# A change to a kernel

A Trainium2 kernel in raw Bass. Each change is traced through the code before it is run; then its result is given, and at the end why.

## The inputs

From the reference program:

~~~python
kernel_name = 'mk_gnn_preln_d4_gnn_r32_d20f0c'
~~~

The reference program's inputs, by name, type and shape:

~~~text
x: float32 [3125, 64]
src: int32 [53125]
dst: int32 [53125]
edge_attr_16: float32 [53125, 16]
edge_attr_64: float32 [53125, 64]
edge_attr_9: float32 [53125, 9]
edge_type_8: int32 [53125]
L0_gnn_W1: float32 [136, 64]
L0_gnn_b1: float32 [64]
L0_gnn_W2: float32 [64, 64]
L0_gnn_b2: float32 [64]
L1_gnn_W: float32 [64, 256]
L1_gnn_W_edge: float32 [16, 256]
L1_gnn_att_src: float32 [4, 64]
L1_gnn_att_dst: float32 [4, 64]
L1_gnn_att_edge: float32 [4, 64]
L1_gnn_bias: float32 [256]
L1_gnn_Wp: float32 [256, 64]
L1_gnn_bp: float32 [64]
L1_gnn_gamma: float32 [64]
L1_gnn_beta: float32 [64]
L2_gnn_W: float32 [64, 64]
L2_gnn_b: float32 [64]
L3_gnn_Wq: float32 [64, 128]
L3_gnn_Cqk: float32 [64, 9, 128]
L3_gnn_Cv: float32 [64, 9, 128]
L3_gnn_k_w1: float32 [64, 64]
L3_gnn_k_b1: float32 [64]
L3_gnn_k_w2: float32 [64, 128]
L3_gnn_k_b2: float32 [128]
L3_gnn_v_w1: float32 [64, 64]
L3_gnn_v_b1: float32 [64]
L3_gnn_v_w2: float32 [64, 128]
L3_gnn_v_b2: float32 [128]
L3_gnn_W_out: float32 [128, 64]
L3_gnn_W_self: float32 [64, 64]
L3_gnn_gamma: float32 [64]
L3_gnn_beta: float32 [64]
~~~

## The kernel

This version passes the check below. Parts that the changes do not touch are left out, as marked.

~~~python
from contextlib import ExitStack
import concourse.bass as bass
from concourse import mybir
F32 = mybir.dt.float32
BF16 = mybir.dt.bfloat16
I32 = mybir.dt.int32
ALU = mybir.AluOpType
ACT = mybir.ActivationFunctionType
AX = mybir.AxisListType
N = 3125
D = 64
E = 53125
PN = 125
NJ = N // PN
W = 128
NT = -(-E // (32 * W)) * 32
EP = NT * W
GT = 4
UG = 8
UT = GT * UG
NI = NT // UT
NW = N + W
# ... lines 23 to 51 left out
def build(nc, A, out):
    with ExitStack() as ctx:
# ... lines 54 to 69 left out
        psum = ctx.enter_context(nc.psum_tensor("psum", [128, 8 * 512], F32))
        bank = [psum[:, b * 512:(b + 1) * 512] for b in range(8)]
# ... lines 72 to 75 left out
        acc = sb("acc", [128, 3, NW])
# ... lines 77 to 109 left out
        with nc.Block() as block:
# ... lines 111 to 151 left out
            def _(dve):
                c = Chain(dve, c_dve)
                c.mark(dve.memset(acc[:], 0.0))
# ... lines 155 to 190 left out
        def transpose_steps(pe, s_t, s_free, src=H):
            for r, (j0, n) in enumerate(rounds(NJ, 4)):
# ... lines 193 to 197 left out
        def transposed_copy_steps(act, s_t, s_free, dst=HT):
            for r, (j0, n) in enumerate(rounds(NJ, 4)):
                act.wait_ge(s_t, r + 1)
                act.activation(dst[0:D, j0 * PN:(j0 + n) * PN], bank[r % 2][0:D, 0:n * PN], ACT.Copy).then_inc(s_free, 1)
        def gather_program(ga, pool, table, width, s_g, s_used, ring=UG, per=1):
            for g in range(NT // GT):
# ... lines 204 to 206 left out
                for t in range(GT):
                    o = ga[:, (k % ring) * GT + t, 0:width]
                    pool.indirect_dma_start(o, None, table, bass.IndirectOffsetOnAxis(
# ... lines 210 to 227 left out
        def bases_of(eng, i, k):
            _, values = nc.values_load_multi_w_load_instructions(
                base_i[0:1, bass.ds(i * UT + k * GT, GT)], engines=[eng.engine], min_val=0, max_val=N - 1,
                skip_runtime_bounds_check_because="a destination is a node")
            return values
        def window_loads(win, eng, i, k, table, width, s_w, s_used, s_step, tiles=range(GT), ring=UG):
            starts = bases_of(eng, i, k)
            wait(eng, s_used, i * UG + (k - ring + 1))
            eng.sem_inc(s_step, 1)
            for t in tiles:
                b = starts[t]
                eng.dma_start(win[:, (k % ring) * GT + t, 0:width], table[bass.ds(b, W), :]).then_inc(s_w[k % ring], 16)
        DR = 4
        def place_load(dl, eng, i, k, s_dl, s_oT, s_step):
            wait(eng, s_oT, i * UG + (k - DR + 1))
            eng.sem_inc(s_step, 1)
            cols = bass.ds((i * UG + k) * GT * W, GT * W)
# ... lines 245 to 248 left out
        def one_hot_ring_step(one, dve, i, k, s_one):
            dve.tensor_tensor(one[:, k * GT:(k + 1) * GT, :], iota_row[:].unsqueeze(1).to_broadcast([128, GT, 128]),
                              dloc[:, bass.ds(i * UT + k * GT, GT)].unsqueeze(2).to_broadcast([128, GT, 128]),
# ... lines 252 to 256 left out
        with nc.Block() as block:
# ... lines 258 to 262 left out
            def _(act):
                ln_std_step(act, n0_var, n0_std, 1)
                transposed_copy_steps(act, n0_t, n0_tc)
                for r, (j0, n) in enumerate(rounds(NJ, 4)):
# ... lines 267 to 270 left out
            def _(pe):
                pe.wait_ge(n0_dve, 8)
                transpose_steps(pe, n0_t, n0_tc)
                for r, (j0, n) in enumerate(rounds(NJ, 4)):
# ... lines 275 to 293 left out
        e0_sp, e0_one, e0_oT, e0_rel, e0_P, e0_pre, e0_ms, e0_S, e0_acc = [sem("e0_" + x) for x in
            ("sp", "one", "oT", "rel", "P", "pre", "ms", "S", "acc")]
# ... lines 296 to 306 left out
        with nc.Block() as block:
# ... lines 308 to 313 left out
            def _(sp):
                def body(i, k):
                    place_load(dl, sp, i, k, e0_dl, e0_oT, e0_sp)
                    cols = bass.ds((i * UG + k) * GT * W, GT * W)
# ... lines 318 to 326 left out
            def _(act):
                def messages(i, k):
# ... lines 329 to 334 left out
                    act.activation(edge_a[:, bass.ds(g * GT, GT), :], P[:, :, D:D + 4], ACT.Copy).then_inc(e0_ms, 1)
# ... lines 336 to 339 left out
            def _(pe):
                def sums(i, k):
                    g = i * UG + k
                    pe.wait_ge(e0_ms, g * 3 + 3)
                    wait(pe, e0_acc, (g - 1) * GT)
                    for t in range(GT):
                        last = pe.matmul(bank[4 + k % 2][0:MS, t * 128:(t + 1) * 128], msg[:, k % 2, t, :], one[:, k * GT + t, :],
                                         start=True, stop=True)
                    last.then_inc(e0_S, 1)
                def body(i, k):
# ... lines 350 to 361 left out
                    if back(i, k, 2):
                        sums(*back(i, k, 2))
                each_group(pe, body)
                sums(NI - 1, UG - 2)
                sums(NI - 1, UG - 1)
            @block.vector
            def _(dve):
                def add_sums(i, k, starts):
                    g = i * UG + k
                    dve.wait_ge(e0_S, g + 1)
                    for t, b in enumerate(starts):
                        wait(dve, e0_acc, g * GT + t)
                        a = acc[0:MS, 0, bass.ds(b, W)]
                        dve.tensor_tensor(a, a, bank[4 + k % 2][0:MS, t * 128:(t + 1) * 128], ALU.add).then_inc(e0_acc, 1)
# ... lines 376 to 382 left out
                def body(i, k):
# ... lines 384 to 390 left out
                    old = back(i, k, 3)
                    if old:
                        starts = bases_of(dve, *old)
                    if before(i, k):
                        with_gathered(*before(i, k))
                    if old:
                        add_sums(*old, starts)
                each_group(dve, body)
                with_gathered(NI - 1, UG - 1)
                for k in range(UG - 3, UG):
                    add_sums(NI - 1, k, bases_of(dve, NI - 1, k))
        layer.close()
        m0_m, m0_dve, m0_f = [sem("m0_" + x) for x in ("m", "dve", "f")]
        with nc.Block() as block:
            @block.tensor
            def _(pe):
                for r, (j0, n) in enumerate(rounds(NJ, 4)):
                    if r >= 2:
                        pe.wait_ge(m0_f, r - 1)
                    for j in range(n):
                        last = pe.matmul(bank[r % 2][0:PN, j * 128:j * 128 + MS], acc[0:MS, 0, (j0 + j) * PN:(j0 + j + 1) * PN],
# ... lines 412 to 414 left out
            def _(dve):
                c = Chain(dve, m0_dve)
                c.link(dve.tensor_tensor(X[:], X[:], H[:], ALU.add))
                for r, (j0, n) in enumerate(rounds(NJ, 4)):
# ... lines 419 to 454 left out
            sems_of["bank"] = psum_bank
# ... lines 456 to 460 left out
        def softmax_dve_0(dve, S, c, c0, heads):
            R = heads * SG
            c.mark(dve.tensor_copy(dsth[:, 0:R].rearrange("p (h t) -> p h t", h=heads), rows_of(dst_f[:, bass.ds(c0, SG)], heads)))
            c.link(dve.tensor_copy(prow[:, 0:heads, 1:SG + 1], rows_of(pl[:, bass.ds(c0, SG)], heads)))
# ... lines 465 to 470 left out
            c.link(dve.tensor_tensor_scan(f1[0:R, :], pen[0:R, 0:128], S["bank"][0:R, 0:128], -BIG, ALU.add, ALU.max))
            dve.sem_inc(S["f1"], 1)
        def softmax_dve_2(dve, S, c, q, c0, heads):
            R = heads * SG
            dve.wait_ge(S["ml"], q + 1)
            c.link(dve.tensor_copy(crow[:, 0:heads, 1:SG + 1], S["bank"][0:1, 256:256 + R].rearrange("p (h t) -> p h t", h=heads)))
            c.link(dve.tensor_tensor_scan(flat(lrow, heads), flat(prow, heads), flat(crow, heads), -BIG, ALU.add, ALU.max))
            c.mark(dve.tensor_copy(crow[:, 0:heads, 0:1], lrow[:, 0:heads, SG:SG + 1]))
            c.link(dve.tensor_tensor(cshift[:, 0:heads, :], lrow[:, 0:heads, 0:SG], rows_of(ql[:, bass.ds(c0, SG)], heads), ALU.add))
# ... lines 480 to 483 left out
            c.link(dve.tensor_copy(ccol[0:R, :], S["bank"][0:R, 384:385]))
            c.link(dve.tensor_tensor_scan(f1[0:R, :], pen[0:R, 0:128], S["bank"][0:R, 0:128], ccol[0:R, 0:1], ALU.add, ALU.max))
# ... lines 486 to 496 left out
        def softmax_pe_0(pe, S, q, heads, scores=am):
# ... lines 498 to 626 left out
        WD = 4 * 64
# ... lines 628 to 645 left out
        HY = WD
        TW = HY + 4
        GW = TW + D
        T1 = dram("T1", [N, GW])
        ytab = acc[0:PN, 1:3, :].rearrange("p a n -> p (a n)")[:, 0:NJ * TW].rearrange("p (j f) -> p j f", f=TW)
# ... lines 651 to 655 left out
        with nc.Block() as block:
            @block.gpsimd
            def _(pool):
                pool.memset(acc[:, 0, :], 0.0).then_inc(n1_p, 1)
# ... lines 660 to 683 left out
            def _(dve):
# ... lines 685 to 699 left out
                c.link(dve.tensor_copy(ytab[:, :, HY:TW], asd[:, :, 0:4]))
# ... lines 701 to 715 left out
                for j in range(1, NJ, 2):
                    dve.wait_ge(n1_y, j + 1)
                    dve.tensor_copy(ytab[:, j, 0:HY], bank[j % 4][0:PN, 0:HY]).then_inc(n1_yo, 1)
                dve.wait_ge(n1_p, 2)
            @block.scalar
            def _(act):
                ln_std_step(act, n1_var, n1_std, 1)
                transposed_copy_steps(act, n1_t, n1_tc)
                for j in range(0, NJ, 2):
                    act.wait_ge(n1_y, j + 1)
                    act.activation(ytab[:, j, 0:HY], bank[j % 4][0:PN, 0:HY], ACT.Copy).then_inc(n1_ye, 1)
            @block.tensor
            def _(pe):
# ... lines 729 to 731 left out
                last.then_inc(n1_pw, 1)
                pe.wait_ge(n1_dve, 15)
                c = Chain(pe, n1_pp)
                for h in range(4):
                    P = slice(64 * (h % 2), 64 * (h % 2) + 64)
                    c.link(pe.matmul(bank[5][0:D, h * D:(h + 1) * D], wT[P, h // 2, :], wp[P, h // 2, :], start=True, stop=True))
                for g in range(2):
                    last = pe.matmul(bank[7][0:PN, 0:D], biasb[:, g, :], wp[:, g, :], start=(g == 0), stop=(g == 1))
                last.then_inc(n1_pw, 1)
                transpose_steps(pe, n1_t, n1_tc)
                pe.wait_ge(n1_tc, len(rounds(NJ, 4)))
                for j in range(NJ):
                    last = pe.matmul(bank[6][0:PN, j * 8:(j + 1) * 8], HT[:, j * PN:(j + 1) * PN],
                                     wsd[:].rearrange("k a h -> k (a h)"), start=True, stop=True)
                last.then_inc(n1_m, 1)
                pe.wait_ge(n1_dve, 17)
                for j in range(NJ):
                    if j >= 4:
                        pe.wait_ge(n1_ye if j % 2 == 0 else n1_yo, (j - 4) // 2 + 1)
                    pe.matmul(bank[j % 4][0:PN, 0:HY], HT[:, j * PN:(j + 1) * PN], ww0[:], start=True, stop=True).then_inc(n1_y, 1)
        layer.close()
        G = NT // GT
        HY = 4 * D
        TW = HY + 4
        CT = 32
        CG = CT // GT
# ... lines 758 to 764 stand in the diff
        e1_w = [sem(f"e1_w{k}") for k in range(UG)]
        e1_dl = [sem(f"e1_dl{k}") for k in range(DR)]
        e1_dr = [sem(f"e1_dr{k}") for k in range(2)]
        (e1_rows, e1_set, e1_oa, e1_one, e1_ta, e1_oT, e1_P, e1_c, e1_al, e1_T, e1_top, e1_r1, e1_x, e1_e, e1_f0, e1_sum, e1_r2,
         e1_rv, e1_rh, e1_ab, e1_B, e1_ex, e1_wy, e1_ms, e1_ml, e1_S, e1_spec, e1_fix, e1_fold, e1_lr, e1_exs, e1_hT, e1_own, e1_acc) = [
            sem("e1_" + x) for x in
            ("rows", "set", "oa", "one", "ta", "oT", "P", "c", "al", "T", "top", "r1", "x", "e", "f0", "sum", "r2",
             "rv", "rh", "ab", "B", "ex", "wy", "ms", "ml", "S", "spec", "fix", "fold", "lr", "exs", "hT", "own", "acc")]
        ga = tmp("ga1", [128, RA * GT, GW])
        gb = acc[:, 1:3, :].rearrange("p a n -> p (a n)")[:, 0:(RG - RA) * GT * GW].rearrange("p (t f) -> p t f", f=GW)
        win = tmp("win1", [128, UT, 24], BF16)
        one = HT_all[:, 0:OR * GT * 128].rearrange("p (t n) -> p t n", n=128)
        oneT = tmp("oneT1", [128, 2, GT * W], BF16)
        dl = tmp("dl1", [128, DR, GT * W], BF16)
        msg = HT_all[:, 1536:1536 + 2 * GT * (D + 4)].rearrange("p (a t f) -> p a t f", a=2, t=GT)
        last_i = tmp("last_i", [128, NT + 1], I32)
        meet = tmp("meet", [128, 3, NT + 1])
        spec = tmp("spec", [128, NT])
        pfirst = tmp("pfirst", [128, NT])
        rows_sg = tmp("rows_sg", [128, 2, 258])
        span = tmp("span", [128, NC])
        gaps = tmp("gaps", [128, 3, CT + 1])
        delta = tmp("delta", [128, CT])
        sel_h = tmp("sel_h", [128, 128])
        sel_o = tmp("sel_o", [128, D + 4])
        lr = tmp("lr", [128, 2, 128])
# ... lines 791 to 813 left out
        def rows_of_group(g, a, b):
            k = g % RG
            return ga[:, k * GT:(k + 1) * GT, a:b] if k < RA else gb[:, (k - RA) * GT:(k - RA + 1) * GT, a:b]
# ... lines 817 to 819 left out
        with nc.Block() as block:
            @block.gpsimd
            def _(pool):
                for g in range(G):
# ... lines 824 to 826 left out
                    for t in range(GT):
                        pool.indirect_dma_start(rows_of_group(g, 0, GW)[:, t, :], None, T1, bass.IndirectOffsetOnAxis(
                            ap=src_i[:, g * GT + t:g * GT + t + 1], axis=0)).then_inc(e1_g[g % RG], 16)
            @block.sync
            def _(sp):
# ... lines 832 to 838 left out
                for g in range(G):
# ... lines 840 to 843 left out
                    starts = bases_of(sp, g // UG, g % UG)
                    if g >= UG:
                        sp.wait_ge(e1_P, g - UG + 1)
                    for t in range(GT):
                        sp.dma_start(win[:, g % UG * GT + t, :], T1W[bass.ds(starts[t], W), :]).then_inc(e1_w[g % UG], 16)
# ... lines 849 to 851 left out
            def _(act):
                def places(g):
                    act.wait_ge(e1_dl[g % DR], (g // DR + 1) * 16)
                    if g >= 2:
                        act.wait_ge(e1_P, g - 1)
                    o = oneT[:, g % 2, :]
                    act.activation(o, dl[:, g % DR, :], ACT.Abs, bias=iota_p[:, 0:1], scale=-1.0).then_inc(e1_ta, 1)
                    act.wait_ge(e1_ta, g + 1)
                    act.activation(o, o, ACT.Relu, bias=ones_c[:, 0:1], scale=-1.0).then_inc(e1_oT, 1)
                def one_hots(g):
                    if g >= OR:
                        act.wait_ge(e1_S, g - OR + 1)
                    t0 = g % OR * GT
                    for t in range(GT):
                        act.activation(one[:, t0 + t, :], iota_row[:], ACT.Abs, bias=dloc[:, g * GT + t:g * GT + t + 1],
                                       scale=-1.0).then_inc(e1_oa, 1)
                    act.wait_ge(e1_oa, (g + 1) * GT)
                    o = one[:, t0:t0 + GT, :]
                    act.activation(o, o, ACT.Relu, bias=ones_c[:, 0:1], scale=-1.0).then_inc(e1_one, 1)
                def loop_weights(g):
                    c, t0 = g // CG, g % CG * GT
                    act.wait_ge(e1_ex, c + 1)
                    if g >= 2:
                        act.wait_ge(e1_S, g - 1)
                    act.activation(msg[:, g % 2, :, D:D + 4], hrow(ex1[:, c % 2, 1, :])[:, :, t0:t0 + GT].rearrange("p h t -> p t h"),
                                   ACT.Copy).then_inc(e1_ml, 1)
                def exponents(c):
                    act.wait_ge(e1_x, c + 1)
                    act.activation(wt, wt, ACT.Exp).then_inc(e1_e, 1)
                    act.activation(tiny[:, 2:3], tiny[:, 1:2], ACT.Exp).then_inc(e1_f0, 1)
                def back_on_edges(c):
                    act.wait_ge(e1_B, c + 1)
                    if c >= 2:
                        act.wait_ge(e1_ms, (c - 1) * CG)
                        act.wait_ge(e1_ml, (c - 1) * CG)
                    act.activation(ex1[:, c % 2].rearrange("p a r -> p (a r)"), lt[:, 256:512], ACT.Copy).then_inc(e1_ex, 1)
                def rows_out(c):
                    act.wait_ge(e1_T, c + 1)
                    if c:
# ... lines 891 to 909 stand in the diff
                    pe.wait_ge(e1_oT, g + 1)
                    pe.wait_ge(e1_w[g % UG], (g // UG + 1) * 64)
                    c, t0 = g // CG, g % CG * GT
                    if g % CG == 0 and c >= 2:
                        pe.wait_ge(e1_al, c - 1)
                    for t in range(GT):
                        for q in range(3):
                            last = pe.matmul(bank[c % 2][:, (t0 + t) * 8:(t0 + t + 1) * 8], oneT[:, g % 2, t * W:(t + 1) * W],
                                             win[:, g % UG * GT + t, q * 8:(q + 1) * 8], start=q == 0, stop=q == 2)
                    last.then_inc(e1_P, 1)
                def sums(g):
                    c = g // CG
                    pe.wait_ge(e1_ms, g + 1)
                    pe.wait_ge(e1_ml, g + 1)
                    pe.wait_ge(e1_one, g + 1)
                    if g >= 2:
                        pe.wait_ge(e1_acc, (g - 1) * GT)
                    for t in range(GT):
                        last = pe.matmul(bank[4 + g % 2][0:D + 4, t * 128:(t + 1) * 128], msg[:, g % 2, t, :],
                                         one[:, g % OR * GT + t, :], start=True, stop=True)
                    last.then_inc(e1_S, 1)
                    if g % CG == 0:
                        pe.wait_ge(e1_exs, c + 1)
                        if c >= 2:
                            pe.wait_ge(e1_fix, c - 1)
                    for t in range(GT):
                        at = g % CG * GT + t
                        last = pe.matmul(part_of(c), exs[:, c % 2, at::CT], rows_of_group(g, TW, GW)[:, t, :], start=at == 0, stop=at == CT - 1)
                    last.then_inc(e1_spec, 1)
                def logits_in_rows(c):
                    pe.wait_ge(e1_al, c + 1)
                    if c:
                        pe.wait_ge(e1_ex, c)
                    pe.transpose(lt[:, 0:128], lg[:, 0, :], ident[:])
                    pe.transpose(lt[:, 128:256], lg[:, 1, :], ident[:]).then_inc(e1_T, 1)
                def tops_in_rows(c):
                    pe.wait_ge(e1_top, c + 1)
                    pe.matmul(rb[:, 0:2 * CT], sel_h[:], diag[:].rearrange("p a t -> p (a t)"), start=True, stop=True).then_inc(e1_r1, 1)
                def sums_in_rows(c):
                    pe.wait_ge(e1_sum, c + 1)
                    pe.matmul(rb[:, 0:2 * CT], sel_h[:], diag[:].rearrange("p a t -> p (a t)"), start=True, stop=True).then_inc(e1_r2, 1)
                def carried_weights(c):
                    pe.wait_ge(e1_rv, c + 1)
                    pe.matmul(rb[0:D + 4, 128:130], sel_o[:], rv[:], start=True, stop=True).then_inc(e1_rh, 1)
                def weights_on_edges(c):
                    pe.wait_ge(e1_ab, c + 1)
                    pe.transpose(lt[:, 256:384], ab[:, 0, :], ident[:])
                    pe.transpose(lt[:, 384:512], ab[:, 1, :], ident[:]).then_inc(e1_B, 1)
                def turned(c):
                    pe.wait_ge(e1_fix, c)
                    pe.transpose(rb[0:D, 256:260], ratio[:], ident[0:4, 0:4]).then_inc(e1_fold, 1)
                def projected(c):
                    pe.wait_ge(e1_hT, c)
                    for h in range(4):
                        last = pe.matmul(rb[0:D, 264:265], ww0[:, h * D:(h + 1) * D], heldT[:, h:h + 1], start=h == 0, stop=h == 3)
                    last.then_inc(e1_own, 1)
                pe.wait_ge(e1_set, 3)
# ... lines 967 to 990 stand in the diff
                acc_n = [0]
                def constants():
                    dve.memset(last_i[:, 0:1], -2).then_inc(e1_set, 1)
                    k.mark(dve.memset(meet[:], 0.0))
                    k.mark(dve.memset(sel_o[:], 0.0))
                    k.mark(dve.memset(fwd[:, 0, CT:CT + 1], -BIG))
                    k.mark(dve.memset(fwd[:, 1, CT:CT + 1], 0.0))
                    k.mark(dve.memset(bwd[:, 0, CT:CT + 1], -BIG))
                    k.mark(dve.memset(bwd[:, 1, CT:CT + 1], 0.0))
                    k.mark(dve.memset(held[:], 0.0))
                    dve.memset(ones_c[:], 1.0).then_inc(e1_set, 1)
                    heads = ident[:].rearrange("p (h t) -> p h t", h=4)
                    k.mark(dve.tensor_reduce(delta[:], ident[:].rearrange("p (h t) -> p t h", h=4), AX.X, ALU.add))
                    k.link(dve.tensor_reduce(tiny[:, 0:4], heads, AX.X, ALU.add))
                    k.mark(dve.tensor_copy(sel_h[:].rearrange("p (h t) -> p h t", h=4), tiny[:, 0:4].unsqueeze(2).to_broadcast([128, 4, CT])))
                    for a in (0, D):
                        k.mark(dve.tensor_copy(sel_o[:, a:a + 4].unsqueeze(2), heads[:, :, 0:1]))
                    k.mark(dve.tensor_scalar(pfirst[:], first[:], -1.0, BIG, ALU.add, ALU.mult))
                    dve.wait_ge(e1_rows, 16)
                    k.mark(dve.tensor_tensor(meet[:, 0, 0:NT], last_i[:, 1:NT + 1], last_i[:, 0:NT], ALU.is_equal))
                    k.mark(dve.tensor_tensor(meet[:, 1, 0:NT], base_i[:], last_i[:, 0:NT], ALU.is_equal))
                    k.mark(dve.tensor_tensor(meet[:, 2, 0:NT - 1], base_i[:, 0:NT - 1], base_i[:, 1:NT], ALU.is_equal))
                    k.mark(dve.tensor_tensor(span[:], base_i[:, 0:NT:CT], last_i[:, CT:NT + 1:CT], ALU.is_equal))
                    ends = last_i[:, CT:NT + 1:CT].unsqueeze(2).to_broadcast([128, NC, CT])
                    k.link(dve.tensor_tensor(spec[:].rearrange("p (c t) -> p c t", c=NC), dst_i[:].rearrange("p (c t) -> p c t", c=NC),
                                             ends, ALU.is_equal))
                    dve.sem_inc(e1_set, 1)
                def logits(c):
# ... lines 1019 to 1027 left out
                    while g < (c + 1) * CG:
# ... lines 1029 to 1031 left out
                        y = ga[:, k0 * GT:(k0 + n) * GT, HY:HY + 4] if k0 < RA else gb[:, (k0 - RA) * GT:(k0 - RA + n) * GT, HY:HY + 4]
# ... lines 1033 to 1089 left out
                                                  ALU.mult, ALU.add))
                    k.mark(dve.tensor_tensor(edge[:, 0, :], fwd[:, 1, 0:CT], meet[:, 1, t0:t0 + CT], ALU.mult))
                    k.link(dve.tensor_tensor(edge[:, 1, :], bwd[:, 1, 1:CT + 1], meet[:, 1, t0 + 1:t0 + CT + 1], ALU.mult))
                    k.mark(dve.tensor_copy(tiny[:, 3:4], edge[:, 0, 0:1]))
                    dve.wait_ge(e1_c, k.n)
                    at_own_row()
                    k.link(dve.tensor_tensor_scan(scan[:, 0, :], same_of(c)[:, 0:128], top[:], ecol[:, 0:1], ALU.mult, ALU.add))
                    k.link(dve.tensor_tensor(ecol[:, 1:2], ecol[:, 1:2], scan[:, 0, 127:128], ALU.add))
                    k.link(dve.tensor_tensor_scan(full[:, ::-1], gap_of(c)[:, 128:0:-1], scan[:, 0, ::-1], ecol[:, 1:2], ALU.add, ALU.max))
                    k.link(dve.reciprocal(full[:], full[:]))
                    k.link(dve.tensor_tensor(ab, wt, full[:].unsqueeze(1).to_broadcast([128, 2, 128]), ALU.mult))
                    dve.sem_inc(e1_ab, 1)
                def carried(c):
                    t0 = c * CT
                    k.link(dve.tensor_tensor(tiny[:, 4:5], tiny[:, 3:4], bwd[:, 1, 0:1], ALU.add))
                    k.link(dve.reciprocal(tiny[:, 4:5], tiny[:, 4:5]))
                    k.mark(dve.scalar_tensor_tensor(rv[:, 0:1], tiny[:, 3:4], tiny[:, 4:5], meet[:, 1, t0:t0 + 1], ALU.mult, ALU.subtract))
                    k.link(dve.scalar_tensor_tensor(rv[:, 1:2], tiny[:, 3:4], tiny[:, 4:5], span[:, c:c + 1], ALU.mult, ALU.mult))
                    dve.sem_inc(e1_rv, 1)
                def ratios(c):
                    dve.wait_ge(e1_rh, c + 1)
                    k.link(dve.tensor_copy(rho[:, c % 2, :], rb[0:D + 4, 128:130]))
                def hold(c):
                    dve.wait_ge(e1_spec, c * CG)
                    k.link(dve.scalar_tensor_tensor(held[:], held[:], rho[0:4, (c - 1) % 2, 1:2], part_of(c - 1), ALU.mult, ALU.add))
                    k.link(dve.tensor_scalar(ratio[:], held[:], rho[0:4, c % 2, 0:1], None, ALU.mult))
                    dve.sem_inc(e1_fix, 1)
# ... lines 1117 to 1124 stand in the diff
                    k.mark(dve.tensor_tensor(a, a, rb[0:D, 264:265], ALU.add))
                    a = acc[D:D + 4, 0, bass.ds(start, 1)]
                    k.mark(dve.scalar_tensor_tensor(a, a, rho[D:D + 4, c % 2, 0:1], a, ALU.mult, ALU.add))
                    dve.wait_ge(e1_c, k.n)
                def weigh(g):
                    c, t0 = g // CG, g % CG * GT
                    dve.wait_ge(e1_ex, c + 1)
                    if g % CG == 0:
                        if c >= 2:
                            dve.wait_ge(e1_spec, (c - 1) * CG)
                        dve.tensor_tensor(hrow(exs[:, c % 2, :]), hrow(ex1[:, c % 2, 0, :]),
                                          spec[:, c * CT:(c + 1) * CT].unsqueeze(1).to_broadcast([128, 4, CT]), ALU.mult).then_inc(e1_exs, 1)
# ... lines 1137 to 1163 stand in the diff
                        tops(c)
                    if x % CG == 2 and soft:
                        highest(c)
                    if x % CG == 3 and soft:
                        sums_of_rows(c)
                    if x % CG == 4 and soft:
                        weights(c)
                    if x % CG == 5 and soft:
# ... lines 1172 to 1185 stand in the diff
        la = tmp("la", [PN, NJ, 4])
        yl = tmp("yl", [PN, 2, 4, D])
        m1_t, m1_dve, m1_la, m1_y, m1_act = [sem("m1_" + x) for x in ("t", "dve", "la", "y", "act")]
        m1_var, m1_std = sem("m1_var"), sem("m1_std")
        XC = tmp("m1_XC", [PN, NJ, D])
        yn = tmp("m1_yn", [PN, NJ, D])
        tab = tmp("m1_tab", [PN, NJ, 2 * D])
        ELU = 2 + 4 * len(rounds(NJ, 4))
        own = lambda j0, n: ytab[:, j0:j0 + n, 0:HY].rearrange("p j (h o) -> p j h o", h=4)
        with nc.Block() as block:
            @block.tensor
            def _(pe):
                for r, (j0, n) in enumerate(rounds(NJ, 4)):
                    if r >= 2:
                        pe.wait_ge(m1_la, r - 1)
                    for j in range(n):
                        last = pe.transpose(bank[r % 2][0:PN, j * 128:j * 128 + D + 4], acc[0:D + 4, 0, (j0 + j) * PN:(j0 + j + 1) * PN],
                                            ident[0:D + 4, 0:D + 4])
                    last.then_inc(m1_t, 1)
            @block.sync
            def _(sp):
                for r, (j0, n) in enumerate(rounds(NJ, 4)):
                    sp.dma_start(ytab[:, j0:j0 + n, :], T1.rearrange("(j p) f -> p j f", p=PN)[:, j0:j0 + n, 0:HY]).then_inc(m1_l[r], 16)
            @block.gpsimd
            def _(pool):
                for r, (j0, n) in enumerate(rounds(NJ, 4)):
                    pool.wait_ge(m1_la, r + 1)
                    pool.wait_ge(m1_l[r], 16)
                    y = own(j0, n)
                    pool.tensor_tensor(y, y, la[:, j0:j0 + n, :].unsqueeze(3).to_broadcast([PN, n, 4, D]), ALU.mult).then_inc(m1_y, 1)
            @block.vector
            def _(dve):
                c = Chain(dve, m1_dve)
                c.link(dve.tensor_scalar(st[:, 6, :], cnt[:], 0.0, None, ALU.is_equal))
                def with_loops(r):
                    j0, n = rounds(NJ, 4)[r]
                    dve.wait_ge(m1_y, r + 1)
                    c.link(dve.tensor_reduce(yl[:, r % 2, 0:n, :], own(j0, n).rearrange("p j h o -> p j o h"), AX.X, ALU.add))
                    c.link(dve.tensor_tensor(XC[:, j0:j0 + n, :], XC[:, j0:j0 + n, :], yl[:, r % 2, 0:n, :], ALU.add))
                for r, (j0, n) in enumerate(rounds(NJ, 4)):
# ... lines 1226 to 1265 left out
        with nc.Block() as block:
            @block.gpsimd
            def _(pool):
                pool.memset(w2kv[:], 0.0).then_inc(n2_z, 1)
                pool.memset(acc[:, 0, :], 0.0).then_inc(n2_z, 1)
# ... lines 1271 to 1315 left out
        e2_pad, e2_one, e2_S, e2_acc, e2_H, e2_h, e2_W, e2_v, e2_sp = [sem("e2_" + x) for x in
            ("pad", "one", "S", "acc", "H", "h", "W", "v", "sp")]
# ... lines 1318 to 1323 left out
        with nc.Block() as block:
# ... lines 1325 to 1328 left out
            def _(sp):
                def body(i, k):
# ... lines 1331 to 1333 left out
                    sp.dma_start(ef[0:D, k % ER, :], A["ea64"][:, bass.ds(g * GT * W, GT * W)]).then_inc(e2_e[k % ER], 16)
# ... lines 1335 to 1367 left out
            def _(act):
# ... lines 1369 to 1375 left out
                def store(i, k):
# ... lines 1377 to 1379 left out
                    act.dma_start(WKV[:, bass.ds(g * GT * 2 * F, GT * 2 * F)], wkvo[:, k % ER, :]).then_inc(e2_o[k % ER], 16)
# ... lines 1381 to 1384 left out
            def _(dve):
# ... lines 1386 to 1393 left out
                def add_sums(i, k):
                    g = i * UG + k
                    starts = bases_of(dve, i, k)
                    dve.wait_ge(e2_S, g + 1)
                    for t, b in enumerate(starts):
                        wait(dve, e2_acc, g * GT + t)
                        half = slice(t % 2 * D, t % 2 * D + D)
                        a = acc[half, 0, bass.ds(b, W)]
                        dve.tensor_tensor(a, a, bank[k % 2][half, t * 128:(t + 1) * 128], ALU.add).then_inc(e2_acc, 1)
                def body(i, k):
# ... lines 1404 to 1406 left out
                    if before(i, k):
                        add_sums(*before(i, k))
# ... lines 1409 to 1411 left out
                add_sums(NI - 1, UG - 1)
# ... lines 1413 to 1416 left out
        with nc.Block() as block:
            @block.tensor
            def _(pe):
                for r, (j0, n) in enumerate(rounds(NJ, 4)):
                    if r >= 2:
                        pe.wait_ge(m2_dve, r - 1)
                    for j in range(n):
                        cols = slice((j0 + j) * PN, (j0 + j + 1) * PN)
                        o = bank[r % 2][0:PN, j * D:(j + 1) * D]
                        pe.matmul(o, acc[:, 0, cols], w2t[:], start=True, stop=False)
# ... lines 1427 to 1429 left out
            def _(dve):
                c = Chain(dve, m2_dve)
                for r, (j0, n) in enumerate(rounds(NJ, 4)):
# ... lines 1433 to 1454 left out
        with nc.Block() as block:
# ... lines 1456 to 1476 left out
            def _(pool):
# ... lines 1478 to 1487 left out
                pool.memset(acc[:, 0:2, :], 0.0).then_inc(n3_p, 1)
# ... lines 1489 to 1497 left out
            def _(act):
                ln_std_step(act, n3_var, n3_std, 1)
                transposed_copy_steps(act, n3_t, n3_tc)
                for r, (j0, n) in enumerate(rounds(NJ, 4)):
# ... lines 1502 to 1505 left out
            def _(pe):
# ... lines 1507 to 1509 left out
                for r, (j0, n) in enumerate(rounds(NJ, 4)):
# ... lines 1511 to 1524 left out
        (e3_one, e3_oa, e3_oT, e3_ta, e3_X, e3_z, e3_Q, e3_q, e3_wq, e3_V, e3_ev, e3_s, e3_S, e3_acc, e3_M, e3_Mx, e3_i,
         e3_pad, e3_sp) = [sem("e3_" + x) for x in
            ("one", "oa", "oT", "ta", "X", "z", "Q", "q", "wq", "V", "ev", "s", "S", "acc", "M", "Mx", "i", "pad", "sp")]
# ... lines 1528 to 1530 left out
        SUMS = 8
# ... lines 1532 to 1546 left out
        oneT = acc[:, 2, 0:2 * GT * W].rearrange("p (a e) -> p a e", a=2)
        qs = acc[:, 2, 2 * GT * W:4 * GT * W].rearrange("p (a e) -> p a e", a=2)
        win = acc[:, 2, 4 * GT * W:4 * GT * W + WR * GT * F].rearrange("p (t f) -> p t f", f=F)
# ... lines 1550 to 1561 left out
        with nc.Block() as block:
            @block.gpsimd
            def _(pool):
# ... lines 1565 to 1571 left out
                for g in range(groups):
                    if g >= GR:
                        pool.wait_ge(e3_X, g - GR + 1)
                    for t in range(GT):
                        pool.indirect_dma_start(ga[:, (g % GR) * GT + t, :], None, XX, bass.IndirectOffsetOnAxis(
# ... lines 1577 to 1582 left out
            def _(sp):
                def weights_load(i, k):
# ... lines 1585 to 1589 left out
                    sp.dma_start(wkv[:, k % 2].rearrange("p t f -> p (t f)"),
                                 WKV[:, bass.ds(g * GT * 2 * F, GT * 2 * F)]).then_inc(e3_n[k % 2], 16)
                def body(i, k):
                    if lag(i, k, 0):
                        g = i * UG + k
                        cols = bass.ds(g * GT * W, GT * W)
# ... lines 1596 to 1608 left out
            def _(act):
# ... lines 1610 to 1614 left out
                def places(i, k):
                    g = i * UG + k
                    act.wait_ge(e3_dl[k % 2], i * (UG // 2 * 16) + (k // 2 + 1) * 16)
                    wait(act, e3_Q, g - 1)
                    o = oneT[:, k % 2, :]
                    act.activation(o, dl[:, k % 2, :], ACT.Abs, bias=iota_p[:, 0:1], scale=-1.0).then_inc(e3_ta, 1)
                    act.wait_ge(e3_ta, g + 1)
                    act.activation(o, o, ACT.Relu, bias=ones_c[:, 0:1], scale=-1.0).then_inc(e3_oT, 1)
                def one_hots(i, k):
# ... lines 1624 to 1626 left out
                    for t in range(GT):
                        act.activation(one[:, t0 + t, :], iota_row[:], ACT.Abs, bias=dloc[:, bass.ds(i * UT + k * GT + t, 1)],
# ... lines 1629 to 1644 left out
                def body(i, k):
# ... lines 1646 to 1650 left out
                    if lag(i, k, 0):
                        places(i, k)
# ... lines 1653 to 1664 left out
            def _(pe):
                def sums(i, k, half):
                    g = i * UG + k
                    if half == 0:
                        pe.wait_ge(e3_M, g + 1)
                        pe.wait_ge(e3_Mx, g * 4 + 4)
                        pe.wait_ge(e3_acc, SPARE + g * 8)
                    else:
                        pe.wait_ge(e3_acc, SPARE + (g * 8 + 4))
                    for t in range(2 * half, 2 * half + 2):
                        o = (t % 2) * 256
                        pe.matmul(bank[6][:, o:o + 128], M3[:, k % 2, t, :], one[:, k % OR * GT + t, :], start=True, stop=True)
                        last = pe.matmul(bank[6][:, o + 128:o + 256], D3[:, k % 2, t, :], ob[:, k % 2, t * W:(t + 1) * W],
                                         start=True, stop=True)
                    last.then_inc(e3_S, 1)
# ... lines 1680 to 1705 left out
                def body(i, k):
# ... lines 1707 to 1710 left out
                    kv, old = lag(i, k, 1), lag(i, k, SUMS)
# ... lines 1712 to 1717 left out
                    for t in range(GT):
                        if kv:
                            products(*kv, t)
                        if old and t == 0:
                            sums(*old, 0)
                        if old and t == 2:
                            sums(*old, 1)
# ... lines 1725 to 1736 left out
            def _(dve):
# ... lines 1738 to 1772 left out
                def add_sums(i, k, half, starts):
                    g = i * UG + k
                    s, kk = k // KG, k % KG
                    dve.wait_ge(S3["ex"], (i * 2 + s) * 2 + 2)
                    for t in range(2 * half, 2 * half + 2):
                        b = starts[t]
                        dve.wait_ge(e3_acc, SPARE + (g * 8 + 2 * t))
                        a = acc[:, 0:2, bass.ds(b, 1)]
                        dve.tensor_tensor(a, a, fac[:, s, 0:2, kk * GT + t:kk * GT + t + 1], ALU.mult).then_inc(e3_acc, 1)
                        dve.wait_ge(e3_acc, SPARE + (g * 8 + 2 * t + 1))
                        if t == 2 * half:
                            dve.wait_ge(e3_S, SPARE + g * 2 + (half + 1))
                        a = acc[:, 0:2, bass.ds(b, W)]
                        dve.tensor_tensor(a, a, bank[6][:, (t % 2) * 256:(t % 2 + 1) * 256].rearrange("p (r n) -> p r n", r=2),
                                          ALU.add).then_inc(e3_acc, 1)
                def exponents(c, q, s):
                    m = softmax_dve_4(dve, S3, c, q, 8)
                    dve.tensor_tensor(ex[:, s, 0, :], am3[:, s], m, ALU.subtract).then_inc(S3["less"], 1)
                    dve.wait_ge(S3["less"], q + 1)
                    dve.sem_inc(S3["sub"], 1)
                def fill(c, s):
                    if c is None:
                        return 1
                    c.link(dve.tensor_copy(exf[:], ex[:, s, 0, :]))
                def body(i, k):
                    p1, p2 = soft_1(i, k), soft_2(i, k)
                    ev, old, val = lag(i, k, 2), lag(i, k, SUMS), lag(i, k, SUMS - 1)
                    if old:
                        starts = bases_of(dve, *old)
# ... lines 1802 to 1818 left out
                    if old:
                        add_sums(*old, 0, starts)
                    if p1:
                        softmax_dve_2(dve, S3, c, q, c0, 8)
                    if p2:
                        exponents(c, q, s)
                    if old:
                        add_sums(*old, 1, starts)
# ... lines 1827 to 1843 left out
        with nc.Block() as block:
            @block.vector
            def _(dve):
                c = Chain(dve, m3_r)
                for n, (a, w) in enumerate(CH):
# ... lines 1849 to 1852 left out
                    dve.tensor_tensor(acc[:, 0, a:a + w], acc[:, 0, a:a + w], r, ALU.mult).then_inc(m3_u, 1)
# ... lines 1854 to 1864 left out
                for r, (j0, n) in enumerate(rounds(NJ, 4)):
# ... lines 1866 to 1869 left out
            def _(pe):
                pe.wait_ge(m3_s, 32)
                def denominators(n):
# ... lines 1873 to 1875 left out
                    pe.matmul(bank[n % 2][:, 0:w], sel_b[:], acc[0:24, 1, a:a + w], start=True, stop=True).then_inc(m3_b, 1)
                denominators(0)
                for n, (a, w) in enumerate(CH):
# ... lines 1879 to 1884 left out
                    pe.matmul(bank[2 + n % 2][0:D, 0:w], w_out[:], acc[:, 0, a:a + w], start=False, stop=True).then_inc(m3_m, 1)
                pe.wait_ge(m3_dve, 7)
                for r, (j0, n) in enumerate(rounds(NJ, 4)):
# ... lines 1888 to 1894 left out
            def _(act):
                for n, (a, w) in enumerate(CH):
# ... lines 1897 to 1904 left out
            def _(sp):
# ... lines 1906 to 1908 left out
                for r, (j0, n) in enumerate(rounds(NJ, 4)):
# ... lines 1910 to 1939 left out
~~~

## The check

Each version is built for the chip and then run in the instruction-level simulator with its race detector on. The run must end, and the outputs must be finite and agree with the reference within bounds. A version can fail by a data race, a semaphore race, a deadlock, NaN or inf, wrong values, a read of memory that it has not written, or a refusal by the build. The simulator fills memory that was never written with NaN and refuses most reads of bytes that still belong to an earlier tile.

## Change 1, to the kernel above

~~~diff
--- before.py
+++ after.py
@@ -758,7 +758,7 @@
         NC = NT // CT
         RG = 19
         RA = 14
-        WEIGH = CG + 5
+        WEIGH = CG + 6
         SCATTER = WEIGH + 1
         OR = 3
         e1_g = [sem(f"e1_g{k}") for k in range(RG)]
@@ -891,19 +891,20 @@
                         act.wait_ge(e1_x, c)
                     act.activation(lr[:].rearrange("p a e -> p (a e)"), lt[:, 0:256], ACT.Copy).then_inc(e1_lr, 1)
                 act.wait_ge(e1_set, 2)
-                for x in range(G + SCATTER + 1):
+                for x in range(-1, G + SCATTER + 1):
                     c = x // CG - 1
-                    if x < G:
-                        places(x)
+                    soft = 0 <= c < NC
+                    if x % CG == 1 and soft:
+                        rows_out(c)
+                    if x % CG == 3 and soft:
+                        exponents(c)
+                    if x % CG == 5 and soft:
+                        back_on_edges(c)
+                    if x + 1 < G:
+                        places(x + 1)
                     if 0 <= x - WEIGH < G:
                         one_hots(x - WEIGH)
                         loop_weights(x - WEIGH)
-                    if x % CG == 0 and 0 <= c < NC:
-                        rows_out(c)
-                    if x % CG == 2 and 0 <= c < NC:
-                        exponents(c)
-                    if x % CG == 4 and 0 <= c < NC:
-                        back_on_edges(c)
             @block.tensor
             def _(pe):
                 def logits(g):
@@ -967,24 +968,24 @@
                 for x in range(G + SCATTER + 1):
                     c = x // CG - 1
                     soft = 0 <= c < NC
+                    if x % CG == 1 and soft:
+                        logits_in_rows(c)
+                    if x % CG == 2 and soft:
+                        tops_in_rows(c)
+                    if x % CG == 4 and soft:
+                        sums_in_rows(c)
+                    if x % CG == 5 and soft:
+                        weights_on_edges(c)
+                    if x % CG == 6 and soft:
+                        carried_weights(c)
+                    if x % CG == 0 and 0 < c - 1 < NC:
+                        turned(c - 1)
+                    if x % CG == 1 and 0 < c - 1 < NC:
+                        projected(c - 1)
+                    if 0 <= x - SCATTER < G:
+                        sums(x - SCATTER)
                     if x < G:
                         logits(x)
-                    if 0 <= x - SCATTER < G:
-                        sums(x - SCATTER)
-                    if x % CG == 0 and soft:
-                        logits_in_rows(c)
-                    if x % CG == 1 and soft:
-                        tops_in_rows(c)
-                    if x % CG == 3 and soft:
-                        sums_in_rows(c)
-                    if x % CG == 4 and soft:
-                        weights_on_edges(c)
-                    if x % CG == 5 and soft:
-                        carried_weights(c)
-                    if x % CG == 6 and soft and c:
-                        turned(c)
-                    if x % CG == 7 and soft and c:
-                        projected(c)
             @block.vector
             def _(dve):
                 k = Chain(dve, e1_c)
@@ -1117,8 +1118,7 @@
                 def turn(c):
                     dve.wait_ge(e1_fold, c)
                     dve.tensor_copy(heldT[:], rb[0:D, 256:260]).then_inc(e1_hT, 1)
-                def settle(c):
-                    start = bases_of(dve, c * CG // UG, c * CG % UG)[0]
+                def settle(c, start):
                     dve.wait_ge(e1_own, c)
                     dve.wait_ge(e1_acc, acc_n[0])
                     a = acc[0:D, 0, bass.ds(start, 1)]
@@ -1137,27 +1137,49 @@
                     y = rows_of_group(g, 0, HY).rearrange("p t (h c) -> p t h c", h=4)
                     w = hrow(ex1[:, c % 2, 0, :])[:, :, t0:t0 + GT].rearrange("p h t -> p t h")
                     dve.tensor_tensor(y, y, w.unsqueeze(3).to_broadcast([128, GT, 4, D]), ALU.mult).then_inc(e1_wy, 1)
+                def halve(g):
+                    y = rows_of_group(g, 0, HY).rearrange("p t (h c) -> p t h c", h=4)
                     dve.wait_ge(e1_wy, 2 * g + 1)
                     dve.tensor_tensor(y[:, :, 0:2, :], y[:, :, 0:2, :], y[:, :, 2:4, :], ALU.add).then_inc(e1_wy, 1)
+                def message(g):
+                    y = rows_of_group(g, 0, HY).rearrange("p t (h c) -> p t h c", h=4)
                     dve.wait_ge(e1_wy, 2 * g + 2)
                     if g >= 2:
                         dve.wait_ge(e1_S, g - 1)
                     dve.tensor_tensor(msg[:, g % 2, :, 0:D], y[:, :, 0, :], y[:, :, 1, :], ALU.add).then_inc(e1_ms, 1)
-                def add_sums(g):
-                    starts = bases_of(dve, g // UG, g % UG)
-                    dve.wait_ge(e1_S, g + 1)
-                    for t, b in enumerate(starts):
-                        if acc_n[0]:
-                            dve.wait_ge(e1_acc, acc_n[0])
-                        a = acc[0:D + 4, 0, bass.ds(b, W)]
-                        dve.tensor_tensor(a, a, bank[4 + g % 2][0:D + 4, t * 128:(t + 1) * 128], ALU.add).then_inc(e1_acc, 1)
-                        acc_n[0] += 1
+                def add_sums(g, t, starts):
+                    if t == 0:
+                        dve.wait_ge(e1_S, g + 1)
+                    if acc_n[0]:
+                        dve.wait_ge(e1_acc, acc_n[0])
+                    a = acc[0:D + 4, 0, bass.ds(starts[t], W)]
+                    dve.tensor_tensor(a, a, bank[4 + g % 2][0:D + 4, t * 128:(t + 1) * 128], ALU.add).then_inc(e1_acc, 1)
+                    acc_n[0] += 1
                 constants()
                 for x in range(G + SCATTER + 1):
                     c = x // CG - 1
                     soft = 0 <= c < NC
-                    if 0 <= x - WEIGH < G:
-                        weigh(x - WEIGH)
+                    new = x - WEIGH if 0 <= x - WEIGH < G else None
+                    old = x - SCATTER if 0 <= x - SCATTER < G else None
+                    settled = x % CG == 1 and 0 < c - 1 < NC
+                    if new is not None:
+                        weigh(new)
+                    if old is not None:
+                        starts = bases_of(dve, old // UG, old % UG)
+                    if settled:
+                        own = bases_of(dve, (c - 1) * CG // UG, (c - 1) * CG % UG)[0]
+                    if old is not None:
+                        add_sums(old, 0, starts)
+                    if new is not None:
+                        halve(new)
+                    if old is not None:
+                        add_sums(old, 1, starts)
+                    if new is not None:
+                        message(new)
+                    if old is not None:
+                        add_sums(old, 2, starts)
+                    if settled:
+                        settle(c - 1, own)
                     if x % CG == 0 and soft:
                         logits(c)
                     if x % CG == 1 and soft:
@@ -1172,14 +1194,12 @@
                         carried(c)
                     if x % CG == 6 and soft:
                         ratios(c)
-                        if c:
-                            hold(c)
                     if x % CG == 7 and soft and c:
-                        turn(c)
+                        hold(c)
                     if x % CG == 0 and 0 < c - 1 < NC:
-                        settle(c - 1)
-                    if 0 <= x - SCATTER < G:
-                        add_sums(x - SCATTER)
+                        turn(c - 1)
+                    if old is not None:
+                        add_sums(old, 3, starts)
         layer.close()
         ytab = tmp("m1_y", [PN, NJ, HY])
         m1_l = [sem(f"m1_l{r}") for r in range(len(rounds(NJ, 4)))]
~~~

### Trace

1. Hunks in order.
- `WEIGH` goes from `CG + 5` to `CG + 6`. With GT=4, CT=32 and CG=8 it is 14, and `SCATTER` is 15.
- ACT: the loop starts at -1, `places` runs one group ahead, and `rows_out`, `exponents` and `back_on_edges` move to phases 1, 3, 5 at the head of the turn. Touches `oneT`, `lt`, `lr`, `wt`, `ex1`.
- PE: the soft stages move to phases 1, 2, 4, 5, 6, then 0 and 1 of the next chunk, ahead of `sums` and `logits`. Touches `lt`, `rb`, banks 4/5, banks 0/1, `part_of`.
- DVE: `settle` takes `start` as an argument.
- DVE: `weigh` splits into `weigh`, `halve`, `message`; `add_sums` takes one tile per call (`e1_wy`, `e1_ms`, `e1_acc`).
- DVE: `hold`, `turn`, `settle` move to phases 7, 0, 1, and `add_sums(old, 3)` ends the turn.

2. Sizes. NT = 13*32 = 416, G = 104, NC = 13. x runs 0..119 on PE and DVE, -1..119 on ACT. Chunk c is soft for x = 8c+8 .. 8c+15. The last chunk, 12, has `hold` at 111, `turned`/`turn` at 112 and `projected`/`settle` at 113, where c = 13 and `0 < 12 < 13`. The last `sums(103)` is at x = 118. No stage falls off the end.

3. ACT first trip. At x = -1, c = -1//8 - 1 = -2, soft is false, and `places(0)` runs. At x = 0, `places(1)` waits only for `dl`. At x, `places(x+1)` waits `e1_P >= x`, which is `logits(x-1)` on PE in turn x-1. PE `logits(x)` needs `e1_oT >= x+1`, made by ACT in turn x-1. Both look backwards. At x = 103, `x + 1 < G` stops it, so 104 places are made. The `oneT` slot g%2 is guarded by that same `e1_P` wait, and the second ACT op on `o` waits for `e1_ta`.

4. Can the soft chain deadlock? Chunk c at phase m:
- m=0: DVE `logits(c)` needs products through 8c+7, issued by PE at x = 8c+7.
- m=1: PE `logits_in_rows` waits `e1_al >= c+1` (DVE m=0) and `e1_ex >= c` (ACT, x = 8c+5). ACT `rows_out` waits `e1_T`. The printed guards need only earlier turns or the head of this turn.
- m=2: PE `tops_in_rows` waits `e1_top`, which DVE phase 1 should make (its increment is not printed).
- m=3: ACT `exponents` waits `e1_x` (DVE `highest`, m=2).
- m=4: PE `sums_in_rows` waits `e1_sum` (DVE m=3).
- m=5: PE `weights_on_edges` waits `e1_ab` (DVE m=4); ACT `back_on_edges` waits `e1_B`.
- m=6: PE `carried_weights` waits `e1_rv` (DVE m=5); DVE `ratios` waits `e1_rh`.
- m=7: DVE `hold`. Next m=0: PE `turned` waits `e1_fix`, DVE `turn` waits `e1_fold`. Next m=1: PE `projected` waits `e1_hT`, DVE `settle` waits `e1_own`.
Each PE stage ahead of `sums` takes its DVE input from an earlier turn, so DVE may block on `e1_S` early in its turn without a cycle.

5. The group pipeline. `weigh(8c)` is at x = 8c+14, phase 6, and waits `e1_ex >= c+1`, made by ACT at 8c+13. `message(g)` and `loop_weights(g)` at g+14 wait `e1_S >= g-1`, i.e. `sums(g-2)` at x = g+13. `sums(g)` at g+15 needs `e1_ms` and `e1_ml` at g+1 (turn g+14) and `e1_acc >= (g-1)*4`. Those adds end with `add_sums(g-2, 3)` in DVE turn g+13. `one_hots(g)` needs `sums(g-3)`, from g+12. No wait looks forward.

6. Gather ring. Does the longer delay starve RG = 19? `logits(c)` at x = 8c+8 needs group 8c+7, in the slot of group 8c-12, whose last user `sums(8c-12)` is in PE turn 8c+3. The pool's wait lines are left out; the distance leaves five turns.

7. Split operations. `weigh` raises `e1_wy` to 2g+1, `halve` waits 2g+1 and raises it to 2g+2, and `message` waits 2g+2. The Trainium skill's VectorE page says the DRAIN does not make a same-engine read-after-write safe; these waits supply it. Each `add_sums` tile waits `e1_acc >= acc_n[0]`, so overlapping windows are ordered. The omitted `e1_S` wait for t > 0 is covered by t = 0 on the same queue. Banks 4/5: PE writes bank 4+g%2 again only after `e1_acc >= (g-1)*4`, all four tiles of g-2.

8. `rb`, shared by PE and DVE. The PSUM page demands guarding by bank.
- `turned(c)` waits `e1_fix >= c`, and DVE's last `rb` read, `ratios(c)`, is a `link` at m=6 before it.
- `turn` reads, then `e1_hT` releases `projected`.
- `settle` reads column 264. Next is `tops_in_rows(c+1)`, behind `e1_top` from `tops`, which DVE issues after `settle` and its `dve.wait_ge(e1_c, k.n)`.
`projected` keeps its four matmuls adjacent, so no other `start=True` clears its bits. The bank is ordered throughout.

9. Other storage. `heldT` is rewritten by `turn(c+1)` after `settle(c)` waited `e1_own`. `ratio` is rewritten by `hold(c+1)` after `turn(c)` waited `e1_fold`. `rho[c%2]` is written at 8c+14, last read by `hold(c+1)` at 8c+23, and rewritten at 8c+30. `ex1[c%2]`: `back_on_edges(c)` waits `e1_ms` and `e1_ml` at (c-1)*8. `exs[c%2]`: `e1_spec >= (c-1)*8`. `lt`: ACT's read is finished before `logits_in_rows` by `e1_ex >= c`.

10. `part_of`. `hold(c)` waits `e1_spec >= 8c`, groups through 8c-1, and reads `part_of(c-1)`. PE may meanwhile run `sums(8c)` into `part_of(c)`. The same overlap was open earlier: SCATTER 14 with `hold` at phase 6. The bank choice is left out, but the set of unordered pairs has not grown. Reuse at chunk c+1 waits `e1_fix >= c`.

11. Does moving `settle` change values? `settle(c)` now runs at x = 8c+17, after three tiles of group 8c+2; before, it ran at 8c+16 after groups through 8c+1. All of chunk c-1 was added in both. Rows 0:D receive an addition, indifferent to order. Rows D:D+4 are multiplied, so extra tiles of chunk c could matter if they carried loop weight for `start`. `pfirst[...] = (first-1)*BIG` points to loop weight only on a node's first edge. If the node is carried in, chunk c then adds zero there; if not, `edge[:,0]` and `meet` are 0 and rho is 0. The masking lines are omitted. The older order already had two groups of chunk c, tile 0 included, added first. The next multiplication, `settle(c+1)`, comes at 8c+25, so the product order is kept.

12. Registers. `own` and `starts` are loaded together, eight values at x%8 = 1, before `add_sums` uses them. `own` is local to the DVE function and does not meet the later lambda. Register capacity is not shown; eight is modest.

13. Weighing. No printed wait looks forward, and each moved buffer or bank keeps an ordering edge. The riskiest new access is `settle`'s late read of `rb[0:D, 264:265]` beside PE's next `tops_in_rows`; the closing line is `dve.wait_ge(e1_c, k.n)` ahead of `tops`. The remaining doubt is over omitted lines: the pool waits, `part_of`, and the soft-stage bodies. The forecast is a pass.

Verdict before the run: it passes the check (chance of passing: 88 in 100).

### Result

The version passed the check. It also gave the right result on a Trainium2 chip.

## Why change 1 passed

A near version failed with a data race:

~~~text
PsumBankConflict: PSUM bank conflict (core 0): DVE READ(psum) and the earlier PE WRITE(psum) both use PSUM bank 3, partitions 0-31, and nothing orders them: the earlier instruction is PE instruction #1828 and engine DVE is only synchronized with PE instructions through #1811.
Prior Instruction I-11398 :  PE Matmult wait:S[e1_top]>=3 out=[dt.float32@psum_set+1536:[[4096, 128], [1, 64]]] in=[dt.float32@diag_set:[[64, 128], [1, 64]], dt.float32@sel_h_set:[[128, 128], [1, 128]]] start_tensor_calc=True stop_tensor_calc=True tile_size=(128, 128) tile_position=(0, 0)  update:S[e1_r1]++1
[cut]
~~~

From that version to this one:

~~~diff
--- before.py
+++ after.py
@@ -1179,4 +1179,6 @@
                     if old is not None:
                         add_sums(old, 2, starts)
+                    if settled:
+                        settle(c - 1, own)
                     if x % CG == 0 and soft:
                         logits(c)
@@ -1197,6 +1199,4 @@
                     if x % CG == 0 and 0 < c - 1 < NC:
                         turn(c - 1)
-                    if settled:
-                        settle(c - 1, own)
                     if old is not None:
                         add_sums(old, 3, starts)
~~~

`settle` is the fragile move. It reads `rb[0:D, 264:265]`, and `rb` sits in PSUM bank 3. The next PE write of that bank is `tops_in_rows`, whose only printed wait is `pe.wait_ge(e1_top, c + 1)`. The order therefore has to come from DVE finishing the read before `tops(c)` raises `e1_top` (its body is left out).

Here `settle(c - 1, own)` stands before the soft stages and ends with `dve.wait_ge(e1_c, k.n)`, so at x = 25 `settle(1)` is complete before `tops(2)`.

The near version called `settle` after the `turn` line, behind `tops` in the same turn. Its message shows the PE matmul waiting `S[e1_top]>=3`, which is `tops_in_rows(2)`, writing 64 columns at `psum_set+1536`, bank 3. The message does not print the DVE read, but the call of `settle` is all that the two versions place differently, and at x = 25 the near version's `settle(1)` reads `rb` after `tops(2)`. The two differ in columns (0 to 63 against 264). The message states the rule by bank and partitions, and the Trainium skill's PSUM page says disjoint columns of one bank and quadrant still collide.

PE's side is held by `e1_own`, raised by `projected` before DVE reads. The other moved PE stages take their inputs from earlier turns. The moved ACT and DVE stages take what they need of other engines from earlier turns or, as `turn` does through `e1_fold`, from a PE stage of the same turn. The adds stay chained by `e1_acc`.

The trace in hindsight. The forecast was right. Step 8 decided it, and step 13 named the very access that the near version broke, with the line that closes it. Steps 6, 10 and 11 rested partly on left-out lines: the pool's waits, the banks of `part_of`, and the masking behind the claim that chunk c adds zero loop weight. Steps 4 and 8 also relied on the unprinted increment of `e1_top` in `tops`; the near version's message confirms PE's wait on it. The pass settles these doubts for the simulator and its test inputs, register space included. The separate chip run gave the right result.

To carry over. When a PSUM read is moved within a software-pipelined loop, find the next write by another engine to the same bank, whatever its columns, and check that this write is released only once the read is complete: by an increment on the read itself, as in `turn`, or on a later compute instruction of its engine, or by a wait or an explicit drain between the read and a `sem_inc`.
